# A change to a kernel

A Trainium2 kernel in Tile. Each change is traced through the code before it is run; then its result is given, and at the end why.

## The inputs

From the reference program:

~~~python
kernel_name = 'mk_decoder_postln_d1_seqx_r4_25ef60'
~~~

The reference program's inputs, by name, type and shape:

~~~text
x: float32 [32, 256, 256]
ctx_1024: float32 [32, 256, 256]
L0_attn_W_in: float32 [1024, 256]
L0_attn_b_in: float32 [1024]
L0_attn_conv_w: float32 [512, 1, 3]
L0_attn_conv_b: float32 [512]
L0_attn_W_x: float32 [96, 512]
L0_attn_W_dt: float32 [512, 64]
L0_attn_b_dt: float32 [512]
L0_attn_A_log: float32 [512, 16]
L0_attn_W_out: float32 [256, 512]
L0_attn_b_out: float32 [256]
L0_xattn_w_q: float32 [256, 256]
L0_xattn_b_q: float32 [256]
L0_xattn_w_k: float32 [256, 256]
L0_xattn_b_k: float32 [256]
L0_xattn_w_v: float32 [256, 256]
L0_xattn_b_v: float32 [256]
L0_xattn_w_o: float32 [256, 256]
L0_xattn_b_o: float32 [256]
L0_ffn_w1: float32 [8, 256, 704]
L0_ffn_w3: float32 [8, 256, 704]
L0_ffn_w2: float32 [8, 704, 256]
~~~

## The kernel

This version passes the check below. Parts that the changes do not touch are left out, as marked.

~~~python
from contextlib import ExitStack
import concourse.bass as bass
import concourse.tile as tile
from concourse import mybir
from concourse.masks import make_identity
from concourse._compat import with_exitstack
F32 = mybir.dt.float32
AF = mybir.ActivationFunctionType
ALU = mybir.AluOpType
AX = mybir.AxisListType
PSUM = bass.MemoryType.PSUM
DRAM = bass.MemoryType.DRAM
P = 128
B, L, D = 32, 256, 256
DI, NS, DTR = 512, 16, 64
NDC = DI // P
CHUNK = 64
NL = 8
DL = 16
NQ = NS // NL
GB = 2
STRIP = DL * GB
NBLK = DI // STRIP
NJ = P // STRIP
STEPS = B * NBLK
AHEAD = 3
HBUFS = 6
RING = 6
H, DK = 16, 16
NG = 4
XP = DTR + 1 + 2 * NS
E, FF = 8, 704
NFC = 6
CT = L // E
LANDING = 4.5
PATIENCE = 15.0
MARGIN = 0.5
EPS = 1e-5
class Clock:
    def __init__(self):
        self.at = {"PE": 0.0, "ACT": 0.0, "DVE": 0.0, "POOL": 0.0, "SP": 0.0}
        self.base = 0.0
        self.now = 0.0
    def spend(self, engine, us, after=0.0):
        self.at[engine] = max(self.at[engine], after, self.base) + us
        return self.at[engine] + 0.3
class Chain:
    def __init__(self, gen, lag):
        self.gen, self.lag, self.over = gen, lag, False
        self.ready, self.engine = 0.0, "SP"
    def time(self):
        t = self.ready() if callable(self.ready) else self.ready
        return t if t is None or self.engine != "DVE" else t + MARGIN
    def step(self, clock, base):
        clock.base = base
        try:
            self.ready, self.engine = next(self.gen)
        except StopIteration:
            self.over = True
def in_order(clock, chains):
    while True:
        live = [(c, c.time()) for c in chains if not c.over]
        if not live:
            return
        able = [(max(t, clock.at[c.engine]), t + c.lag, n, c) for n, (c, t) in enumerate(live)
                if t is not None]
        assert able, "no chain can go on"
        first = min(able)
        rivals = [x for x in able if x[3].engine == first[3].engine and x[0] <= first[0] + 0.15]
        start, _, _, c = min(rivals, key=lambda x: x[1:3])
        clock.now = max(clock.now, start)
        c.step(clock, start)
@with_exitstack
def decoder_kernel(ctx: ExitStack, tc: tile.TileContext, a: dict, out: bass.AP):
    nc = tc.nc
    clock = Clock()
    spend = clock.spend
    cpool = ctx.enter_context(tc.tile_pool(name="const", bufs=1))
    dram = ctx.enter_context(tc.tile_pool(name="dram", bufs=1, space=DRAM))
    ident = cpool.tile([P, P], F32, name="ident")
    make_identity(nc, ident)
    power = cpool.tile([P, 2, 1], F32, name="power")
    nc.gpsimd.memset(power, -0.5)
    x2d = dram.tile([B, L, D], F32, name="x2d")
    ph = ctx
    ph.enter_context(tc.manual_schedule())
    wp = ph.enter_context(tc.tile_pool(name="w", bufs=1))
    keep = ph.enter_context(tc.tile_pool(name="keep", bufs=1))
    unit1 = ph.enter_context(tc.tile_pool(name="unit1", bufs=1))
    unit2 = ph.enter_context(tc.tile_pool(name="unit2", bufs=2))
    unit3 = ph.enter_context(tc.tile_pool(name="unit3", bufs=3))
    esp = ph.enter_context(tc.tile_pool(name="esp", bufs=4))
    ldp = ph.enter_context(tc.tile_pool(name="ldp", bufs=AHEAD + 1))
    hp = ph.enter_context(tc.tile_pool(name="hp", bufs=HBUFS))
    small = ph.enter_context(tc.tile_pool(name="small", bufs=4))
    bcd = ph.enter_context(tc.tile_pool(name="bcd", bufs=2, space=DRAM))
    ps_bu = ph.enter_context(tc.tile_pool(name="ps_bu", bufs=1, space=PSUM))
    ps_mm = ph.enter_context(tc.tile_pool(name="ps_mm", bufs=RING, space=PSUM))
    xs, x1s, cts = {}, {}, {}
    def load_x(b):
        xs[b] = unit2.tile([P, 2, D], F32, tag="x", name=f"x_{b}")
        nc.sync.dma_start(xs[b], a["x"][b].rearrange("(t p) d -> p t d", p=P))
        xs_at[b] = clock.now + LANDING
    def load_x1(b):
        x1s[b] = unit2.tile([P, 2, D], F32, tag="x1", name=f"x1_{b}")
        nc.sync.dma_start(x1s[b], a["x"][b].rearrange("(t p) d -> p t d", p=P))
    def load_ctx(b):
        cts[b] = unit1.tile([P, 2, L], F32, tag="ctxT", name=f"ctxT_{b}")
        nc.sync.dma_start(cts[b], a["ctxT"][b].rearrange("(k p) t -> p k t", p=P))
    def weight(name, rows, cols):
        t = wp.tile([P, rows // P, cols], F32, name=name)
        nc.sync.dma_start(t, a[name].rearrange("(k p) c -> p k c", p=P))
        return t
    def column(name, cols):
        t = wp.tile([P, cols], F32, name=name)
        nc.sync.dma_start(t, a[name])
        return t
    def row(name):
        t = wp.tile([P, D], F32, name=name)
        nc.sync.dma_start(t, a[name].partition_broadcast(P))
        return t
    w_in = weight("w_in", D, 2 * DI)
    b_in = column("b_in", 2 * NDC)
    conv_w = column("conv_w", NDC * 3)
    conv_b = column("conv_b", NDC)
    w_x = wp.tile([P, NDC, XP], F32, name="w_x")
    nc.gpsimd.memset(w_x[:, :, DTR : DTR + 1], 0.0)
    src = a["w_x"].rearrange("(k p) c -> p k c", p=P)
    nc.sync.dma_start(w_x[:, :, :DTR], src[:, :, :DTR])
    nc.sync.dma_start(w_x[:, :, DTR + 1 :], src[:, :, DTR:])
    w_dt = wp.tile([DTR + 1, DI], F32, name="w_dt")
    nc.sync.dma_start(w_dt[:DTR], a["w_dt"])
    for c in range(NDC):
        src = a["b_dt"][:, c : c + 1].rearrange("p o -> o p")
        nc.sync.dma_start(w_dt[DTR:, c * P : (c + 1) * P], src)
    one = wp.tile([P, 1], F32, name="one")
    nc.gpsimd.memset(one, 0.0)
    nc.gpsimd.memset(one[DTR : DTR + 1], 1.0)
    a_neg = wp.tile([P, NJ, GB, NDC * NQ], F32, name="a_neg")
    src = a["a_log"].rearrange("(j r g) (k n) -> j g k r n", r=DL, g=GB, n=NL)
    for k in range(NDC * NQ):
        for j in range(NJ):
            for g in range(GB):
                nc.sync.dma_start(a_neg[:, j, g, k : k + 1], src[j, g, k].unsqueeze(2))
    nc.scalar.preload_act_table_set("natural_log_exp_and_others")
    nc.scalar.activation(a_neg, a_neg, AF.Exp)
    nc.vector.tensor_scalar_mul(a_neg, a_neg, -1.0)
    b_out = row("b_out")
    w_k = weight("w_k", D, NG * P)
    b_k = column("b_k", NG)
    w_v = weight("w_v", D, D)
    w_out = weight("w_out", DI, D)
    w_q = weight("w_q", D, NG * P)
    b_q = column("b_q", NG)
    w_o = weight("w_o", D, D)
    b_o = row("b_o")
    b_v = wp.tile([P, 2, 1], F32, name="b_v")
    nc.sync.dma_start(b_v, a["b_v"].rearrange("(k p o) -> p k o", p=P, o=1))
    xpad = keep.tile([P, NDC, L + 2], F32, name="xpad")
    for i in range(2):
        nc.vector.tensor_scalar_mul(xpad[:, :, i], b_in[:, :NDC], -1.0)
    for k in range(3):
        t = small.tile([P, NDC], F32, tag="ln_st", name="tap_b")
# ... lines 164 to 166 left out
    taps = keep.tile([P, NDC * 3, P], F32, name="taps")
# ... lines 168 to 170 left out
    for i in range(3):
        t = keep.tile([P, GB, NQ, L], F32, name=f"da_{i}")
        nc.gpsimd.memset(t, 0.0)
        das.append(t)
    sel_y = keep.tile([P, GB, STRIP], F32, name="sel_y")
    nc.gpsimd.memset(sel_y, 0.0)
    for g in range(GB):
        at = sel_y[:, g].rearrange("p (r g) -> p g r", g=GB)[:, g]
        nc.gpsimd.memset(at, 1.0)
        for base, sign in ((0, 1), (NL - 1, -1)):
# ... lines 181 to 189 left out
    sel_b = keep.tile([XP - NS, NQ, P], F32, name="sel_b")
    nc.gpsimd.memset(sel_b, 0.0)
    nc.gpsimd.affine_select(
# ... lines 193 to 195 left out
        fill=1.0,
        base=-DTR - 1,
        pattern=[[-NL, NQ], [0, DL], [-1, NL]],
        channel_multiplier=1,
    )
    v = keep.tile([P, 2, H, 32], F32, name="v")
    nc.gpsimd.memset(v, 0.0)
    nc.gpsimd.memset(v[:, :, :, DK : DK + 1], 1.0)
    mpad = keep.tile([P, 2, NG, P], F32, name="mpad")
    nc.gpsimd.memset(mpad, 0.0)
    asking = []
    free = [0.0] * RING
    def take(n, rank, t):
        asking.append(rank)
        def when():
            if len(free) < n or min(asking) < rank:
                return None
            return max(t, sorted(free)[n - 1])
        yield when, "PE"
        asking.remove(rank)
        free.sort()
        del free[:n]
    def done(n, t):
        free.extend(n * [t])
    def bank(name):
        return ps_mm.tile([P, 2 * L], F32, tag="mm", name=name)
    bv = unit1.tile([P, 2, P], F32, tag="xT", name="bv")
    nc.vector.tensor_copy(bv, b_v.to_broadcast([P, 2, P]))
    ps = bank("ps_bv")
    for k in range(2):
        nc.tensor.matmul(ps[:, :D], bv[:, k, :], w_o[:, k, :], start=(k == 0), stop=(k == 1))
    nc.vector.tensor_tensor(b_o, ps[:, :D], b_o, ALU.add)
    MM = 0.43
    EV = {1: 0.47, 2: 0.6, 4: 1.06}
    VE = {1: 0.41, 2: 0.69}
    GP = {1: 0.7, 2: 1.27, 4: 2.36}
    def layernorm(tiles, t):
        n = len(tiles)
        mv = small.tile([P, n, 2], F32, tag="ln_mv", name="ln_mv")
        for i, x in enumerate(tiles):
            st = small.tile([P, 6], F32, tag="ln_st", name="ln_st")
            nc.vector.bn_stats(st, x)
            nc.vector.bn_aggr(mv[:, i, :], st)
        yield spend("DVE", 0.6 * n, t), "POOL"
        rstd = small.tile([P, n, 1], F32, tag="ln_rstd", name="ln_rstd")
        nc.gpsimd.tensor_scalar_add(rstd, mv[:, :, 1:2], EPS)
        nc.gpsimd.tensor_tensor(rstd, rstd, power[:, :n, :], ALU.pow)
        off = small.tile([P, n, 1], F32, tag="ln_off", name="ln_off")
# ... lines 244 to 250 left out
        return spend("ACT", 0.6 * n)
    def transposes(src):
        ps = bank("ps_tr").rearrange("p (k t n) -> p k t n", k=2, t=2)
        for k in range(2):
            for t in range(2):
                nc.tensor.transpose(ps[:, k, t, :], src[:, t, k * P : (k + 1) * P], ident)
        return ps.rearrange("p k t n -> p k (t n)"), spend("PE", 0.6)
    def product(name, lefts, rights):
        ps = bank(name).rearrange("p (j n) -> p j n", j=2)
        for j in range(2):
            terms = list(zip(lefts(j), rights(j)))
            for k, (l, r) in enumerate(terms):
                nc.tensor.matmul(ps[:, j, :], l, r, start=(k == 0), stop=(k == len(terms) - 1))
        return ps, spend("PE", 2 * len(terms) * MM)
    def biased(dst, f, bias, ps, c2, first=0):
        for c in (2 * c2, 2 * c2 + 1):
            nc.scalar.activation(
                dst[:, c], ps[:, c % 2], f, bias=bias[:, first + c : first + c + 1]
            )
        return spend("ACT", 2 * EV[1])
    xs_at, xps, dds, sress, bcds, ygs, spread, silus = {}, {}, {}, {}, {}, {}, {}, []
    gated, stored = {}, []
    def exps():
        nc.scalar.preload_act_table_set("natural_log_exp_and_others")
        spend("ACT", 1.28)
    def pre(b):
        yield from take(1, 3, xs_at[b])
        ps, t = transposes(xs.pop(b))
        yield t, "ACT"
        xT = unit1.tile([P, 2, L], F32, tag="xT", name=f"xT_{b}")
# ... lines 281 to 283 left out
        def project(m2):
            return product(
                "ps_in",
                lambda j: [w_in[:, k, (2 * m2 + j) * P : (2 * m2 + j + 1) * P] for k in range(2)],
                lambda j: [xT[:, k, :] for k in range(2)],
            )
# ... lines 290 to 298 left out
        for m2, (ps, t) in enumerate(pss):
# ... lines 300 to 305 left out
        sres = unit3.tile([P, NDC, L], F32, tag="sres", name=f"sres_{b}")
# ... lines 307 to 314 left out
        for c2 in range(2):
            ps, t = product(
                "ps_conv",
                lambda j: [taps[:, 3 * (2 * c2 + j) + k, :] for k in range(3)],
                lambda j: [xpad[:, 2 * c2 + j, k : k + L] for k in range(3)],
            )
            pss.append(ps)
            yield t - 0.3, "PE" if c2 == 0 else "ACT"
        spend("ACT", 1.28)
        u = unit1.tile([P, NDC, L], F32, tag="u", name=f"u_{b}")
        for c2 in range(2):
            t = biased(u, AF.Silu, conv_b, pss[c2], c2)
            done(1, t)
        nc.scalar.activation(sres, sres, AF.Silu)
        spend("ACT", EV[4])
        sress[b] = sres
        while silus:
            silus.pop(0)()
        exps()
        yield from take(1, 3, t)
        ps = bank("ps_x")[:, :L]
        for k in range(NDC):
            nc.tensor.matmul(
                ps[:XP], w_x[:, k, :], u[:, k, :], start=(k == 0), stop=(k == NDC - 1)
            )
        yield spend("PE", NDC * MM), "ACT"
        xp = unit2.tile([P, L], F32, tag="xp", name=f"xp_{b}")
        nc.scalar.activation(xp[:XP], ps[:XP], AF.Identity, bias=one[:XP])
        t = spend("ACT", EV[1])
        done(1, t)
        xps[b] = xp
        bcds[b] = bcd.tile([NS, L], F32, tag="bcd", name=f"bcd_{b}")
# ... lines 347 to 359 left out
        z = unit1.tile([P, NDC, L], F32, tag="delta", name=f"delta_{b}")
        e = unit1.tile([P, NDC, L], F32, tag="e", name=f"ez_{b}")
        for c2, (ps, t) in enumerate(pss):
            cc = slice(2 * c2, 2 * c2 + 2)
            nc.scalar.activation(e[:, cc], ps, AF.Abs)
            nc.scalar.activation(z[:, cc], ps, AF.Relu)
            t = spend("ACT", 2 * EV[2], t)
            done(1, t)
        nc.scalar.activation(e, e, AF.Exp, scale=-1.0)
        yield spend("ACT", EV[4]), "POOL"
        for h in range(2):
            cc = slice(2 * h, 2 * h + 2)
            lost = unit1.tile([P, 2, L], F32, tag="xT", name=f"lost_{b}")
            nc.gpsimd.tensor_scalar(lost, e[:, cc], 1.0, -1.0, op0=ALU.add, op1=ALU.add)
            nc.gpsimd.tensor_tensor(lost, e[:, cc], lost, ALU.subtract)
            nc.gpsimd.tensor_tensor(z[:, cc], z[:, cc], lost, ALU.add)
            yield spend("POOL", 3 * GP[2]), "POOL" if h == 0 else "ACT"
        nc.scalar.activation(e, e, AF.Ln, bias=1.0)
        yield spend("ACT", EV[4]), "POOL"
        nc.gpsimd.tensor_tensor(z, z, e, ALU.add)
        yield spend("POOL", GP[4]), "POOL"
        while b >= 2 and b - 2 not in gated:
            yield lambda: gated.get(b - 2), "SP"
        dds[b] = bcd.tile([2, DI, L], F32, tag="dd", name=f"dd_{b}")
        nc.sync.dma_start(dds[b][0].rearrange("(c p) t -> p c t", p=P), z)
        load_c(b)
        nc.gpsimd.tensor_tensor(u, z, u, ALU.mult)
        t = spend("POOL", GP[4])
        yield t, "SP"
        nc.sync.dma_start(dds[b][1].rearrange("(c p) t -> p c t", p=P), u)
        spread[b] = t + 3.0
    def pres():
        for b in range(B):
            yield from pre(b)
        while silus:
            silus.pop(0)()
    loads, lds_at, c_bcs, b_bcs, das_of, bus, hs = {}, {}, {}, {}, {}, {}, {}
    decayed, recurred, summable = {}, {}, {}
    h_free = [0.0] * HBUFS
    def load_step(i):
        b, k = divmod(i, NBLK)
        t = ldp.tile([P, 2, GB, L], F32, tag="ld", name=f"ld_{b}_{k}")
        for s in range(2):
            src = dds[b][s, k * STRIP : (k + 1) * STRIP].rearrange("(r g) t -> r (g t)", g=GB)
            nc.sync.dma_start(
                t[:, s].rearrange("p g t -> p (g t)"),
                src.unsqueeze(1).to_broadcast([DL, NL, GB * L]),
            )
        loads[i] = t
        lds_at[i] = clock.now + LANDING
    def load_c(b):
        t = unit2.tile([P, NQ, L], F32, tag="c_bc", name=f"c_bc_{b}")
        for q in range(NQ):
            src = bcds[b][q * NL : (q + 1) * NL]
            nc.sync.dma_start(t[:, q], src.unsqueeze(0).to_broadcast([DL, NL, L]))
        c_bcs[b] = t
    def spread_b(b):
        t = ps_bu.tile([P, NQ, L], F32, tag="b_bc", name=f"b_bc_{b}")
        xp = xps.pop(b)
        for q in range(NQ):
            nc.tensor.matmul(t[:, q, :], sel_b[:, q, :], xp[: XP - NS], start=True, stop=True)
        b_bcs[b] = t, spend("PE", NQ * MM)
# ... lines 422 to 440 left out
    def scan():
        for i in range(AHEAD):
            yield lambda: spread.get(0), "SP"
            load_step(i)
        spread_b(0)
        for i in range(STEPS):
            b, k = divmod(i, NBLK)
            if i + AHEAD < STEPS:
                yield lambda: spread.get((i + AHEAD) // NBLK), "SP"
                load_step(i + AHEAD)
            yield max(lds_at[i], b_bcs[b][1], recurred.get(i - 1, 0.0) - 0.3 - MARGIN), "DVE"
            b_bc = b_bcs[b][0]
            for g in range(GB):
                if g:
                    yield t - 0.3 - MARGIN, "DVE"
                bu = ps_bu.tile([P, NQ, L], F32, tag="bu", name="bu")
                nc.vector.tensor_tensor(
                    bu, loads[i][:, 1, g].unsqueeze(1).to_broadcast([P, NQ, L]), b_bc, ALU.mult
                )
                t = spend("DVE", 0.66)
                if g == GB - 1:
                    del loads[i]
                    if k == NBLK - 1 and b + 1 < B:
                        yield t, "PE"
                        spread_b(b + 1)
                t -= 0.3 + MARGIN
                if g == 0:
                    yield lambda: (
                        max(t, decayed[i], min(h_free)) if i in decayed and h_free else None
                    ), "DVE"
                    h_free.sort()
                    del h_free[0]
                    h = hs[i] = hp.tile([P, GB, NQ, L], F32, tag="h", name="h")
                else:
                    yield t, "DVE"
                nc.vector.tensor_tensor_scan(
                    h[:, g].rearrange("p q t -> p (q t)"),
                    das_of[i][:, g].rearrange("p q t -> p (q t)"),
                    bu.rearrange("p q t -> p (q t)"),
                    0.0,
                    op0=ALU.mult,
                    op1=ALU.add,
                )
                t = spend("DVE", 1.17)
            del das_of[i]
            recurred[i] = t
    def weighted():
        for i in range(STEPS):
            yield lambda: recurred.get(i), "POOL"
            c_bc = c_bcs[i // NBLK].unsqueeze(1).to_broadcast([P, GB, NQ, L])
            nc.gpsimd.tensor_tensor(hs[i], hs[i], c_bc, ALU.mult)
            summable[i] = spend("POOL", GP[4])
    def sums():
        for i in range(NJ - 1, STEPS, NJ):
# ... lines 495 to 498 left out
            for g in range(GB):
                for q in range(NQ):
                    for j in range(NJ):
                        nc.tensor.matmul(
                            y[32 * j : 32 * j + 32, :],
                            sel_y[:, g, :],
                            hs[i - NJ + 1 + j][:, g, q, :],
                            start=(g == 0 and q == 0),
                            stop=(g == GB - 1 and q == NQ - 1),
                            tile_position=(0, 32 * j),
                            skip_group_check=True,
                        )
            t = spend("PE", GB * NQ * MM + 0.3)
            h_free.extend(NJ * [t])
            for j in range(NJ):
                del hs[i - j]
            yield t, "DVE"
            if c == 0:
                ygs[b] = unit2.tile([P, NDC, L], F32, tag="yg", name=f"yg_{b}")
            nc.vector.tensor_tensor(ygs[b][:, c, :], y, sress[b][:, c, :], ALU.mult)
            t = spend("DVE", VE[1])
            done(1, t)
            if c == NDC - 1:
                gated[b] = t
    kts, x1Ts, attended, oSs, ending = {}, {}, [], [], []
    def keys():
        for b in range(B):
            load_ctx(b)
            t0 = clock.now + LANDING
            yield lambda: max(t0, attended[-1] if b else 0.0) if len(attended) >= b else None, "PE"
            ctxT = cts.pop(b)
            kT = unit1.tile([P, NG, L], F32, tag="kT", name=f"kT_{b}")
            for g2 in range(2):
                yield from take(1, 4, t0)
                ps, t = product(
                    "ps_qk",
                    lambda j: [
                        w_k[:, k, (2 * g2 + j) * P : (2 * g2 + j + 1) * P] for k in range(2)
                    ],
                    lambda j: [ctxT[:, k, :] for k in range(2)],
                )
                yield t, "ACT"
                t = biased(kT, AF.Identity, b_k, ps, g2)
                done(1, t)
            yield from take(1, 4, t0)
            ps, t = product(
                "ps_v",
                lambda t: [ctxT[:, k, t * P : (t + 1) * P] for k in range(2)],
                lambda t: [w_v[:, k, :] for k in range(2)],
            )
            yield t, "ACT"
            nc.scalar.copy(v[:, :, :, :DK], ps.rearrange("p t (h d) -> p t h d", d=DK))
            t = spend("ACT", EV[2])
            done(1, t)
            kts[b] = kT, t
    def mixes():
        for b in range(B):
            if b >= 2:
                yield lambda: stored[b - 2] + 3.0 if len(stored) >= b - 1 else None, "SP"
            load_x1(b)
            yield clock.now + LANDING, "POOL"
            x1 = x1s[b]
            nc.gpsimd.tensor_tensor(
                x1, x1, b_out.unsqueeze(1).to_broadcast([P, 2, D]), ALU.add
            )
            spend("POOL", GP[2])
            yield lambda: gated.get(b), "PE"
            yield from take(1, 2, gated[b])
            yg = ygs.pop(b)
            ps, t = product(
                "ps_out",
                lambda t: [yg[:, k, t * P : (t + 1) * P] for k in range(NDC)],
                lambda t: [w_out[:, k, :] for k in range(NDC)],
            )
            yield t, "DVE"
            nc.vector.tensor_tensor(x1, ps, x1, ALU.add)
            t = spend("DVE", VE[2])
            done(1, t)
            t = yield from layernorm([x1[:, t, :] for t in range(2)], t)
            yield lambda: None if x1Ts else t, "PE"
            yield from take(1, 2, t)
            ps, t = transposes(x1)
            yield t, "ACT"
            x1T = unit1.tile([P, 2, L], F32, tag="x1T", name=f"x1T_{b}")
            nc.scalar.copy(x1T, ps)
            t = spend("ACT", EV[2])
            done(1, t)
            x1Ts[b] = x1T, t
            yield t, "POOL"
            nc.gpsimd.tensor_tensor(x1, x1, b_o.unsqueeze(1).to_broadcast([P, 2, D]), ALU.add)
            spend("POOL", GP[2])
    def attn(b):
        yield lambda: x1Ts[b][1] if b in x1Ts else None, "PE"
        x1, (x1T, tx) = x1s.pop(b), x1Ts[b]
        qT = unit1.tile([P, NG, L], F32, tag="qT", name=f"qT_{b}")
        for g2 in range(2):
            yield from take(1, 2, tx)
            ps, t = product(
                "ps_qk",
                lambda j: [w_q[:, k, (2 * g2 + j) * P : (2 * g2 + j + 1) * P] for k in range(2)],
                lambda j: [x1T[:, k, :] for k in range(2)],
            )
            yield t, "ACT"
            tq = biased(qT, AF.Identity, b_q, ps, g2)
            done(1, tq)
        del x1Ts[b]
        yield lambda: max(tq, kts[b][1]) if b in kts else None, "PE"
        kT = kts.pop(b)[0]
        def scores(g, left, right):
            ss = [bank("s").rearrange("p (t n) -> p t n", t=2) for _ in range(4)]
            for t in range(2):
                for j in range(4):
                    r = 32 * j
                    nc.tensor.matmul(
                        ss[j][:, t, :],
                        left[r : r + 32, g, t * P : (t + 1) * P],
                        right[r : r + 32, g, :],
                        start=True,
                        stop=True,
                    )
            return ss, spend("PE", 2 * MM + 0.5)
        t = tq
        for g in range(NG):
            yield from take(4, 2, tq)
            ss, ts = scores(g, qT, kT)
            for j, s in enumerate(ss):
                yield ts, "DVE"
                nc.vector.tensor_reduce(mpad[:, :, g, 32 * j + DK], s, AX.X, ALU.max)
                t = spend("DVE", VE[2])
                done(1, t)
        for g2 in range(2):
            yield from take(1, 2, t)
            ps = bank("ps_m").rearrange("p (j t n) -> p j t n", j=2, t=2)
            for j in range(2):
                for n in range(2):
                    nc.tensor.transpose(ps[:, j, n, :], mpad[:, n, 2 * g2 + j, :], ident)
            yield spend("PE", 0.6), "DVE"
            q2 = qT[:, 2 * g2 : 2 * g2 + 2, :]
            nc.vector.tensor_tensor(q2, q2, ps.rearrange("p j t n -> p j (t n)"), ALU.subtract)
            tq = spend("DVE", VE[2])
            done(1, tq)
        def attend(g, ess):
            oT = bank("ps_oT")[:, :L]
            for k in range(2):
                for j in range(4):
                    nc.tensor.matmul(
                        oT[32 * j : 32 * j + 32, :],
                        v[:, k, 4 * g + j, :],
                        ess[j][:, k, :],
                        start=(k == 0),
                        stop=(k == 1),
                        tile_position=(0, 32 * j),
                        skip_group_check=True,
                    )
            return oT, spend("PE", 2 * MM + 0.3)
        last, oS, te = None, None, 0.0
        for g in range(NG + 1):
            if g < NG:
                yield from take(4, 2, tq)
                ss, ts = scores(g, kT, qT)
            if g:
                yield from take(1, 0, te)
                oT, to = attend(g - 1, last)
            if g < NG:
                ess = []
                for s in ss:
                    yield ts, "ACT"
                    es = esp.tile([P, 2, L], F32, tag="es", name="es")
                    nc.scalar.activation(es, s, AF.Exp, scale=1.0 / DK**0.5)
                    ess.append(es)
                    te = spend("ACT", EV[2])
                    done(1, te)
                last = ess
            else:
                attended.append(to)
            if g:
                if g % 2:
                    yield lambda: None if oSs else to, "ACT"
                    oS = unit1.tile([P, 2, L], F32, tag="oT", name="oS")
                else:
                    yield to, "ACT"
                nc.scalar.copy(oS[:, (g - 1) % 2, :], oT)
                t = spend("ACT", EV[1])
                done(1, t)
# ... lines 683 to 685 left out
    def finishes():
        for b in range(B):
            yield from finish(b)
    def finish(b):
        att = unit1.tile([P, 2, H, DK], F32, tag="att", name=f"att_{b}")
        HH = H // 2
        for g2 in range(2):
# ... lines 693 to 702 left out
            rec = small.tile([P, 2, HH, 1], F32, tag="rec", name="rec")
# ... lines 704 to 714 left out
        ps, t = transposes(att.rearrange("p t h d -> p t (h d)"))
        yield t, "ACT"
        aT = unit1.tile([P, 2, L], F32, tag="aT", name=f"aT_{b}")
# ... lines 718 to 721 left out
        ps, t = product(
            "ps_o",
            lambda t: [aT[:, k, t * P : (t + 1) * P] for k in range(2)],
            lambda t: [w_o[:, k, :] for k in range(2)],
        )
# ... lines 727 to 734 left out
    def attns():
        for b in range(B):
            yield from attn(b)
    REST = FF - (NFC - 1) * P
    FOUR = P // CT
    LATE = 2
    UNITS = [
# ... lines 742 to 747 left out
    class Buffers:
        def __init__(self, own):
            self.own, self.units = own, []
            self.free = {"w13": [0.0, 0.0], "w2": [0.0] if own else 3 * [0.0]}
        def w13(self):
            if self.own:
                t = unit2.tile([P, 2, FF], F32, tag="w13", name="w13")
                return [t[:, k] for k in range(2)]
            return [ldp.tile([P, FF], F32, tag="ld", name="w13y") for _ in range(2)]
        def w2(self):
            if self.own:
                t = unit1.tile([P, NFC, D], F32, tag="w2", name="w2")
                return [t[:, :3], t[:, 3:]]
            return [hp.tile([P, 3, D], F32, tag="h", name="w2y") for _ in range(2)]
        def h(self, u, n):
            m = 2 * L // n
            if self.own:
                t = unit1.tile([P, 3 * m, n], F32, tag="h_ff", name=f"h_{u}")
                return [t[:, b * m : b * m + m, :] for b in range(3)]
            return [
                unit1.tile([P, m, n], F32, tag=tag, name=f"h_{tag}_{u}")
                for tag in ("u", "delta", "e")
            ]
        def x(self, u):
            pool, tag = (unit2, "xe") if self.own else (unit3, "sres")
            return pool.tile([P, 2, D], F32, tag=tag, name=f"xe_{u}")
        def xT(self, u):
            tag = "x2T" if self.own else "xT"
            return unit1.tile([P, 2, 2, P], F32, tag=tag, name=f"x2T_{u}")
    def fetches(bufs, kind):
        n = 0
        yield lambda: 0.0 if bufs.own or len(gated) == B else None, "SP"
        while todo or n < len(bufs.units):
            if n == len(bufs.units):
                bufs.units.append(todo.pop(0))
            u = bufs.units[n]
            n += 1
            for which in ("w1", "w3") if kind == "w13" else ("w2",):
                for e in sorted(set(UNITS[u][1])):
                    yield lambda: min(bufs.free[kind]) if bufs.free[kind] else None, "SP"
                    bufs.free[kind].remove(min(bufs.free[kind]))
                    if kind == "w13":
                        t = bufs.w13()
                        for k in range(2):
                            nc.sync.dma_start(t[k], a[which][e, k * P : (k + 1) * P])
                    else:
                        t = bufs.w2()
                        src = a["w2"][e, : 3 * P].rearrange("(k p) d -> p k d", p=P)
                        nc.sync.dma_start(t[0], src)
                        src = a["w2"][e, 3 * P : 5 * P].rearrange("(k p) d -> p k d", p=P)
                        nc.sync.dma_start(t[1][:, :2, :], src)
                        nc.sync.dma_start(t[1][:REST, 2, :], a["w2"][e, 5 * P :])
                    w_tiles[u, which, e] = t
                    w_at[u, which, e] = clock.now + 2 * LANDING
    def rows_of(t, u, j):
        (b, e) = UNITS[u][0][j], UNITS[u][1][j]
        return t[b : b + FOUR, CT * e : CT * (e + 1), :]
    def load_xe(bufs, u):
        xes[u] = bufs.x(u)
        for j in range(2):
            nc.sync.dma_start(xes[u][:, j, :], rows_of(x2d, u, j))
        x_at[u] = clock.now + LANDING
    def input_of(u):
        last = UNITS[u][0][1] + FOUR - 1
        return stored[last] + 3.0 if len(stored) > last else None
    def expert_unit(bufs, u, follower):
# ... lines 814 to 818 left out
        FS = [(e, f) for e in ee for f in range(NFC - 1)] + [(e, NFC - 1) for e in ee]
# ... lines 820 to 824 left out
        ps = bank("ps_xe").rearrange("p (k e n) -> p k e n", k=2, e=2)
# ... lines 826 to 831 left out
        tx = spend("ACT", EV[2])
# ... lines 833 to 848 left out
        def weights(which, b):
            need = [(u, which, FS[m_in * b + i][0]) for i in range(m_in)]
            return lambda: max(w_at[x] for x in need) if all(x in w_at for x in need) else None
        def parts(b):
            if m_in * b + m_in <= len(FS) - len(ee):
                return [(P, 0, m_in)]
            return [(P, 0, m_in - len(ee)), (REST, m_in - len(ee), m_in)]
# ... lines 856 to 871 left out
        def silu():
            for b in range(3):
                for m, i, j in parts(b):
                    nc.scalar.activation(h[b][:m, i:j, :], h[b][:m, i:j, :], AF.Silu)
            th.append(spend("ACT", 2.4))
# ... lines 877 to 929 left out
        for j in range(2):
            nc.sync.dma_start(rows_of(out, u, j), xe[:, j, :])
    def units(bufs):
        n = 0
        while todo or n < len(bufs.units):
            yield lambda: 0.0 if n < len(bufs.units) or not todo else None, "SP"
            if n < len(bufs.units):
                u = bufs.units[n]
                n += 1
                follower = lambda: bufs.units[n] if n < len(bufs.units) else None
                yield from expert_unit(bufs, u, follower)
    load_x(0)
    xs_at[0] = LANDING
    chains = [
        Chain(decays(), -3.0),
        Chain(weighted(), -2.0),
        Chain(scan(), 0.0),
        Chain(sums(), 0.0),
        Chain(mixes(), -3.0),
        Chain(attns(), -3.0),
        Chain(finishes(), -3.0),
        Chain(pres(), 1.0),
        Chain(keys(), 1.5),
    ]
    for own in (True, False):
        bufs = Buffers(own)
        chains += [Chain(fetches(bufs, "w13"), 0.0), Chain(fetches(bufs, "w2"), 0.0)]
        chains += [Chain(units(bufs), 3.0)]
    in_order(clock, chains)
def _laid_out(i):
    import numpy as np
    def heads(w):
        p = np.zeros((H, 32) + w.shape[1:], w.dtype)
        p[:, :DK] = w.reshape((H, DK) + w.shape[1:])
        return p
    def columns(v):
        v = v.reshape(-1, P, int(np.prod(v.shape[1:], dtype=int)))
        return v.transpose(1, 0, 2).reshape(P, -1)
    b_k = heads(i["L0_xattn_b_k"])
    b_k[:, DK] = 1.0
    return {
        "x": i["x"],
        "ctxT": i["ctx_1024"].transpose(0, 2, 1),
        "w_in": i["L0_attn_W_in"].T,
        "b_in": columns(i["L0_attn_b_in"]),
        "conv_w": columns(i["L0_attn_conv_w"]),
        "conv_b": columns(i["L0_attn_conv_b"]),
        "w_x": i["L0_attn_W_x"].T,
        "w_dt": i["L0_attn_W_dt"].T,
        "b_dt": columns(i["L0_attn_b_dt"]),
        "a_log": columns(i["L0_attn_A_log"]),
        "w_out": i["L0_attn_W_out"].T,
        "b_out": i["L0_attn_b_out"],
        "w_q": heads(i["L0_xattn_w_q"]).reshape(NG * P, D).T,
        "b_q": columns(heads(i["L0_xattn_b_q"]).reshape(-1)),
        "w_k": heads(i["L0_xattn_w_k"]).reshape(NG * P, D).T,
        "b_k": columns(b_k.reshape(-1)),
        "w_v": i["L0_xattn_w_v"].T,
        "b_v": i["L0_xattn_b_v"],
        "w_o": i["L0_xattn_w_o"].T,
        "b_o": i["L0_xattn_b_o"],
        "w1": i["L0_ffn_w1"],
        "w3": i["L0_ffn_w3"],
        "w2": i["L0_ffn_w2"],
    }
def kernel(**inputs):
# ... lines 996 to 1000 left out
    for name, v in _laid_out({k: np.asarray(v) for k, v in inputs.items()}).items():
        v = np.ascontiguousarray(v)
        arrays[f"in_{name}"] = v
        aps[name] = nc.dram_tensor(
            f"in_{name}", v.shape, mybir.dt.from_np(v.dtype), kind="ExternalInput"
        ).ap()
    out = nc.dram_tensor("out", (B, L, D), F32, kind="ExternalOutput").ap()
# ... lines 1008 to 1012 left out
~~~

## The check

Each version is built for the chip and then run in the instruction-level simulator with its race detector on. The run must end, and the outputs must be finite and agree with the reference within bounds. A version can fail by a data race, a semaphore race, a deadlock, NaN or inf, wrong values, a read of memory that it has not written, or a refusal by the build. The simulator fills memory that was never written with NaN and refuses most reads of bytes that still belong to an earlier tile. Tile gives a tile its slot at its first write; tiles of one tag take their slots in the order in which the code first writes them, while other ready work may be reordered; a deadlock over slots is found when the kernel is built.

## Change 1, to the kernel above

~~~diff
--- before.py
+++ after.py
@@ -42,8 +42,16 @@
         self.base = 0.0
         self.now = 0.0
     def spend(self, engine, us, after=0.0):
-        self.at[engine] = max(self.at[engine], after, self.base) + us
+        import sys
+        from collections import defaultdict
+        if not hasattr(self,"busy"): self.idle=defaultdict(float); self.busy=defaultdict(float)
+        st_=max(self.at[engine], after, self.base)
+        self.idle[engine,sys._getframe(1).f_lineno]+=st_-self.at[engine]
+        self.busy[engine]+=us
+        self.at[engine] = st_ + us
         return self.at[engine] + 0.3
+TR = []
+VERB = False
 class Chain:
     def __init__(self, gen, lag):
         self.gen, self.lag, self.over = gen, lag, False
@@ -64,11 +72,21 @@
             return
         able = [(max(t, clock.at[c.engine]), t + c.lag, n, c) for n, (c, t) in enumerate(live)
                 if t is not None]
+        if not able:
+            for c,t in live:
+                g=c.gen
+                while g.gi_yieldfrom is not None and hasattr(g.gi_yieldfrom,'gi_frame'): g=g.gi_yieldfrom
+                print(c.gen.gi_code.co_name,g.gi_frame.f_lineno,t)
         assert able, "no chain can go on"
         first = min(able)
         rivals = [x for x in able if x[3].engine == first[3].engine and x[0] <= first[0] + 0.15]
         start, _, _, c = min(rivals, key=lambda x: x[1:3])
         clock.now = max(clock.now, start)
+        nm_=c.gen.gi_code.co_name
+        if TR and 2540<start<2700 and nm_ in TR:
+            g=c.gen
+            while g.gi_yieldfrom is not None and hasattr(g.gi_yieldfrom,'gi_frame'): g=g.gi_yieldfrom
+            print('P',nm_,c.engine,'ready %.1f start %.1f'%(c.time(),start),'line',g.gi_frame.f_lineno)
         c.step(clock, start)
 @with_exitstack
 def decoder_kernel(ctx: ExitStack, tc: tile.TileContext, a: dict, out: bass.AP):
@@ -119,6 +137,19 @@
         t = wp.tile([P, D], F32, name=name)
         nc.sync.dma_start(t, a[name].partition_broadcast(P))
         return t
+    def heads(n):
+        w = wp.tile([P, 2, D], F32, name="w_" + n)
+        src = a["w_" + n].rearrange("(k p) (h c) -> p k h c", p=P, c=32)
+        for k in range(2):
+            dst = w[:, k].rearrange("p (h c) -> p h c", c=DK)
+            nc.sync.dma_start(dst, src[:, k, :, :DK])
+        bias = wp.tile([P, 2], F32, name="b_" + n)
+        for h in range(H):
+            r = DK * (h % 8)
+            j = 32 * (h % 4)
+            src = a["b_" + n][j : j + DK, h // 4 : h // 4 + 1]
+            nc.sync.dma_start(bias[r : r + DK, h // 8 : h // 8 + 1], src)
+        return w, bias
     w_in = weight("w_in", D, 2 * DI)
     b_in = column("b_in", 2 * NDC)
     conv_w = column("conv_w", NDC * 3)
@@ -146,12 +177,10 @@
     nc.scalar.activation(a_neg, a_neg, AF.Exp)
     nc.vector.tensor_scalar_mul(a_neg, a_neg, -1.0)
     b_out = row("b_out")
-    w_k = weight("w_k", D, NG * P)
-    b_k = column("b_k", NG)
+    w_k, b_k = heads("k")
     w_v = weight("w_v", D, D)
     w_out = weight("w_out", DI, D)
-    w_q = weight("w_q", D, NG * P)
-    b_q = column("b_q", NG)
+    w_q, b_q = heads("q")
     w_o = weight("w_o", D, D)
     b_o = row("b_o")
     b_v = wp.tile([P, 2, 1], F32, name="b_v")
@@ -201,8 +230,10 @@
     v = keep.tile([P, 2, H, 32], F32, name="v")
     nc.gpsimd.memset(v, 0.0)
     nc.gpsimd.memset(v[:, :, :, DK : DK + 1], 1.0)
-    mpad = keep.tile([P, 2, NG, P], F32, name="mpad")
-    nc.gpsimd.memset(mpad, 0.0)
+    kT = keep.tile([P, NG, L], F32, name="kT")
+    nc.gpsimd.memset(kT, 1.0)
+    qT = keep.tile([P, NG, L], F32, name="qT")
+    tops = keep.tile([P, 2, H], F32, name="tops")
     asking = []
     free = [0.0] * RING
     def take(n, rank, t):
@@ -215,6 +246,12 @@
         asking.remove(rank)
         free.sort()
         del free[:n]
+    def more(n):
+        if sum(t <= clock.now for t in free) < n or len(asking) > 1 and min(asking) < 2:
+            return 0
+        free.sort()
+        del free[:n]
+        return n
     def done(n, t):
         free.extend(n * [t])
     def bank(name):
@@ -225,7 +262,7 @@
     for k in range(2):
         nc.tensor.matmul(ps[:, :D], bv[:, k, :], w_o[:, k, :], start=(k == 0), stop=(k == 1))
     nc.vector.tensor_tensor(b_o, ps[:, :D], b_o, ALU.add)
-    MM = 0.43
+    MM = 0.47
     EV = {1: 0.47, 2: 0.6, 4: 1.06}
     VE = {1: 0.41, 2: 0.69}
     GP = {1: 0.7, 2: 1.27, 4: 2.36}
@@ -268,7 +305,7 @@
                 dst[:, c], ps[:, c % 2], f, bias=bias[:, first + c : first + c + 1]
             )
         return spend("ACT", 2 * EV[1])
-    xs_at, xps, dds, sress, bcds, ygs, spread, silus = {}, {}, {}, {}, {}, {}, {}, []
+    xs_at, xps, dds, sress, bcds, ygs, us, spread, silus = {}, {}, {}, {}, {}, {}, {}, {}, []
     gated, stored = {}, []
     def exps():
         nc.scalar.preload_act_table_set("natural_log_exp_and_others")
@@ -321,16 +358,20 @@
             pss.append(ps)
             yield t - 0.3, "PE" if c2 == 0 else "ACT"
         spend("ACT", 1.28)
-        u = unit1.tile([P, NDC, L], F32, tag="u", name=f"u_{b}")
+        u = unit2.tile([P, NDC, L], F32, tag="u", name=f"u_{b}")
         for c2 in range(2):
             t = biased(u, AF.Silu, conv_b, pss[c2], c2)
             done(1, t)
+        us[b] = u, t
         nc.scalar.activation(sres, sres, AF.Silu)
         spend("ACT", EV[4])
         sress[b] = sres
         while silus:
             silus.pop(0)()
         exps()
+    def sizes(b):
+        yield lambda: us[b][1] if b in us else None, "PE"
+        u, t = us[b]
         yield from take(1, 3, t)
         ps = bank("ps_x")[:, :L]
         for k in range(NDC):
@@ -388,8 +429,13 @@
         yield t, "SP"
         nc.sync.dma_start(dds[b][1].rearrange("(c p) t -> p c t", p=P), u)
         spread[b] = t + 3.0
+        del us[b]
+    def steps():
+        for b in range(B):
+            yield from sizes(b)
     def pres():
         for b in range(B):
+            yield lambda: 0.0 if len(us) < 2 else None, "PE"
             yield from pre(b)
         while silus:
             silus.pop(0)()
@@ -448,6 +494,18 @@
             if i + AHEAD < STEPS:
                 yield lambda: spread.get((i + AHEAD) // NBLK), "SP"
                 load_step(i + AHEAD)
+            if k==0 or VERB:
+                def where(g):
+                    while g.gi_yieldfrom is not None and hasattr(g.gi_yieldfrom,'gi_frame'): g=g.gi_yieldfrom
+                    return g.gi_frame.f_lineno if g.gi_frame else None
+                print('S',b,k,round(clock.now,1),'free',len(free),{a:round(t-clock.now,1) for a,t in clock.at.items()},[(x.gen.gi_code.co_name,where(x.gen),x.time() and round(x.time()-clock.now,1)) for x in chains if x.gen.gi_frame and not x.over],'hs',len(hs))
+            if i in (16*18,16*22):
+                if i==16*22:
+                    for e_,v_ in sorted(clock.idle.items(),key=lambda x:str(x[0])):
+                        if v_>1: print("IDLE",e_,round(v_/4,2))
+                    print('BUSY',{e_:round(v_/4,1) for e_,v_ in clock.busy.items()})
+                clock.idle.clear(); clock.busy.clear()
+            if i==STEPS-1: print('END1',clock.now)
             yield max(lds_at[i], b_bcs[b][1], recurred.get(i - 1, 0.0) - 0.3 - MARGIN), "DVE"
             b_bc = b_bcs[b][0]
             for g in range(GB):
@@ -457,7 +515,7 @@
                 nc.vector.tensor_tensor(
                     bu, loads[i][:, 1, g].unsqueeze(1).to_broadcast([P, NQ, L]), b_bc, ALU.mult
                 )
-                t = spend("DVE", 0.66)
+                t = spend("DVE", 0.71)
                 if g == GB - 1:
                     del loads[i]
                     if k == NBLK - 1 and b + 1 < B:
@@ -481,7 +539,7 @@
                     op0=ALU.mult,
                     op1=ALU.add,
                 )
-                t = spend("DVE", 1.17)
+                t = spend("DVE", 1.23)
             del das_of[i]
             recurred[i] = t
     def weighted():
@@ -508,7 +566,7 @@
                             tile_position=(0, 32 * j),
                             skip_group_check=True,
                         )
-            t = spend("PE", GB * NQ * MM + 0.3)
+            t = spend("PE", GB * NQ * MM + 0.1)
             h_free.extend(NJ * [t])
             for j in range(NJ):
                 del hs[i - j]
@@ -521,25 +579,31 @@
             if c == NDC - 1:
                 gated[b] = t
     kts, x1Ts, attended, oSs, ending = {}, {}, [], [], []
+    def spread_heads(dst, flat):
+        for g in range(NG):
+            for j in range(4):
+                h = 4 * g + j
+                r = DK * (h % 8)
+                nc.sync.dma_start(dst[32 * j : 32 * j + DK, g, :], flat[r : r + DK, h // 8, :])
     def keys():
         for b in range(B):
             load_ctx(b)
             t0 = clock.now + LANDING
             yield lambda: max(t0, attended[-1] if b else 0.0) if len(attended) >= b else None, "PE"
             ctxT = cts.pop(b)
-            kT = unit1.tile([P, NG, L], F32, tag="kT", name=f"kT_{b}")
-            for g2 in range(2):
-                yield from take(1, 4, t0)
-                ps, t = product(
-                    "ps_qk",
-                    lambda j: [
-                        w_k[:, k, (2 * g2 + j) * P : (2 * g2 + j + 1) * P] for k in range(2)
-                    ],
-                    lambda j: [ctxT[:, k, :] for k in range(2)],
-                )
-                yield t, "ACT"
-                t = biased(kT, AF.Identity, b_k, ps, g2)
-                done(1, t)
+            yield from take(1, 4, t0)
+            ps, t = product(
+                "ps_qk",
+                lambda j: [w_k[:, k, j * P : (j + 1) * P] for k in range(2)],
+                lambda j: [ctxT[:, k, :] for k in range(2)],
+            )
+            yield t, "ACT"
+            flat = unit1.tile([P, 2, L], F32, tag="k_flat", name=f"k_flat_{b}")
+            tk = biased(flat, AF.Identity, b_k, ps, 0)
+            done(1, tk)
+            yield tk, "SP"
+            spread_heads(kT, flat)
+            tk = clock.now + LANDING
             yield from take(1, 4, t0)
             ps, t = product(
                 "ps_v",
@@ -550,7 +614,7 @@
             nc.scalar.copy(v[:, :, :, :DK], ps.rearrange("p t (h d) -> p t h d", d=DK))
             t = spend("ACT", EV[2])
             done(1, t)
-            kts[b] = kT, t
+            kts[b] = max(t, tk)
     def mixes():
         for b in range(B):
             if b >= 2:
@@ -590,53 +654,61 @@
     def attn(b):
         yield lambda: x1Ts[b][1] if b in x1Ts else None, "PE"
         x1, (x1T, tx) = x1s.pop(b), x1Ts[b]
-        qT = unit1.tile([P, NG, L], F32, tag="qT", name=f"qT_{b}")
-        for g2 in range(2):
-            yield from take(1, 2, tx)
-            ps, t = product(
-                "ps_qk",
-                lambda j: [w_q[:, k, (2 * g2 + j) * P : (2 * g2 + j + 1) * P] for k in range(2)],
-                lambda j: [x1T[:, k, :] for k in range(2)],
-            )
-            yield t, "ACT"
-            tq = biased(qT, AF.Identity, b_q, ps, g2)
-            done(1, tq)
+        yield from take(1, 2, tx)
+        ps, t = product(
+            "ps_qk",
+            lambda j: [w_q[:, k, j * P : (j + 1) * P] for k in range(2)],
+            lambda j: [x1T[:, k, :] for k in range(2)],
+        )
+        yield t, "ACT"
+        flat = unit1.tile([P, 2, L], F32, tag="q_flat", name=f"q_flat_{b}")
+        tq = biased(flat, AF.Identity, b_q, ps, 0)
+        done(1, tq)
+        yield tq, "SP"
+        spread_heads(qT, flat)
+        tq = clock.now + LANDING
         del x1Ts[b]
-        yield lambda: max(tq, kts[b][1]) if b in kts else None, "PE"
-        kT = kts.pop(b)[0]
-        def scores(g, left, right):
-            ss = [bank("s").rearrange("p (t n) -> p t n", t=2) for _ in range(4)]
+        yield lambda: max(tq, kts[b]) if b in kts else None, "PE"
+        def scores(heads, left, right, n):
+            ss = [bank("s").rearrange("p (t n) -> p t n", t=2) for _ in heads]
             for t in range(2):
-                for j in range(4):
-                    r = 32 * j
+                for h, s in zip(heads, ss):
+                    g, r = h // 4, 32 * (h % 4)
                     nc.tensor.matmul(
-                        ss[j][:, t, :],
-                        left[r : r + 32, g, t * P : (t + 1) * P],
-                        right[r : r + 32, g, :],
+                        s[:, t, :],
+                        left[r : r + n, g, t * P : (t + 1) * P],
+                        right[r : r + n, g, :],
                         start=True,
                         stop=True,
                     )
-            return ss, spend("PE", 2 * MM + 0.5)
-        t = tq
-        for g in range(NG):
-            yield from take(4, 2, tq)
-            ss, ts = scores(g, qT, kT)
-            for j, s in enumerate(ss):
+            return ss, spend("PE", 2 * MM + 0.2)
+        h = 0
+        while h < H:
+            yield from take(2, 2, tq)
+            n = 2 + more(2 if h % 4 == 0 else 0)
+            ss, ts = scores(range(h, h + n), qT, kT, DK)
+            for s in ss:
                 yield ts, "DVE"
-                nc.vector.tensor_reduce(mpad[:, :, g, 32 * j + DK], s, AX.X, ALU.max)
+                nc.vector.tensor_reduce(tops[:, :, h], s, AX.X, ALU.max)
                 t = spend("DVE", VE[2])
                 done(1, t)
-        for g2 in range(2):
-            yield from take(1, 2, t)
-            ps = bank("ps_m").rearrange("p (j t n) -> p j t n", j=2, t=2)
-            for j in range(2):
-                for n in range(2):
-                    nc.tensor.transpose(ps[:, j, n, :], mpad[:, n, 2 * g2 + j, :], ident)
-            yield spend("PE", 0.6), "DVE"
-            q2 = qT[:, 2 * g2 : 2 * g2 + 2, :]
-            nc.vector.tensor_tensor(q2, q2, ps.rearrange("p j t n -> p j (t n)"), ALU.subtract)
-            tq = spend("DVE", VE[2])
-            done(1, tq)
+                h += 1
+        yield from take(1, 2, t)
+        ps = bank("ps_m")[: 2 * H, :P]
+        nc.tensor.transpose(ps, tops.rearrange("p t h -> p (t h)"), ident)
+        yield spend("PE", 0.2), "ACT"
+        rows = unit1.tile([2 * H, P], F32, tag="rows", name=f"rows_{b}")
+        nc.scalar.activation(rows, ps, AF.Identity, scale=-1.0)
+        t = spend("ACT", 0.35)
+        done(1, t)
+        yield t, "SP"
+        for t in range(2):
+            for g in range(NG):
+                for j in range(4):
+                    h = t * H + 4 * g + j
+                    r = 32 * j + DK
+                    nc.sync.dma_start(qT[r : r + 1, g, t * P : (t + 1) * P], rows[h : h + 1, :])
+        tq = clock.now + LANDING
         def attend(g, ess):
             oT = bank("ps_oT")[:, :L]
             for k in range(2):
@@ -650,17 +722,18 @@
                         tile_position=(0, 32 * j),
                         skip_group_check=True,
                     )
-            return oT, spend("PE", 2 * MM + 0.3)
+            return oT, spend("PE", 2 * MM + 0.15)
         last, oS, te = None, None, 0.0
         for g in range(NG + 1):
-            if g < NG:
-                yield from take(4, 2, tq)
-                ss, ts = scores(g, kT, qT)
-            if g:
-                yield from take(1, 0, te)
-                oT, to = attend(g - 1, last)
-            if g < NG:
-                ess = []
+            ess = []
+            while g < NG and len(ess) < 4:
+                yield from take(2, 2, tq)
+                n = 2 + more(0 if ess else 2)
+                h = 4 * g + len(ess)
+                ss, ts = scores(range(h, h + n), kT, qT, DK + 1)
+                if g and not ess:
+                    yield from take(1, 0, te)
+                    oT, to = attend(g - 1, last)
                 for s in ss:
                     yield ts, "ACT"
                     es = esp.tile([P, 2, L], F32, tag="es", name="es")
@@ -668,8 +741,10 @@
                     ess.append(es)
                     te = spend("ACT", EV[2])
                     done(1, te)
-                last = ess
-            else:
+            last, before = ess, last
+            if g == NG:
+                yield from take(1, 2, te)
+                oT, to = attend(g - 1, before)
                 attended.append(to)
             if g:
                 if g % 2:
@@ -766,7 +841,7 @@
                 return [t[:, b * m : b * m + m, :] for b in range(3)]
             return [
                 unit1.tile([P, m, n], F32, tag=tag, name=f"h_{tag}_{u}")
-                for tag in ("u", "delta", "e")
+                for tag in ("delta", "e", "k_flat")
             ]
         def x(self, u):
             pool, tag = (unit2, "xe") if self.own else (unit3, "sres")
@@ -937,6 +1012,7 @@
                 u = bufs.units[n]
                 n += 1
                 follower = lambda: bufs.units[n] if n < len(bufs.units) else None
+                print('unit',u,'at',round(clock.now,1), len(recurred)/16)
                 yield from expert_unit(bufs, u, follower)
     load_x(0)
     xs_at[0] = LANDING
@@ -949,6 +1025,7 @@
         Chain(attns(), -3.0),
         Chain(finishes(), -3.0),
         Chain(pres(), 1.0),
+        Chain(steps(), 0.5),
         Chain(keys(), 1.5),
     ]
     for own in (True, False):
@@ -956,6 +1033,7 @@
         chains += [Chain(fetches(bufs, "w13"), 0.0), Chain(fetches(bufs, "w2"), 0.0)]
         chains += [Chain(units(bufs), 3.0)]
     in_order(clock, chains)
+    print('END2',clock.at)
 def _laid_out(i):
     import numpy as np
     def heads(w):
~~~

### Trace

1. The diff, hunk by hunk.
 - `spend`, `in_order`, `scan`, `units`, the last line: bookkeeping and prints.
 - `heads(n)`: packed `w_k`, `w_q` `[P,2,256]` and biases `[P,2]`.
 - `kT`, `qT`, `tops` become single `keep` tiles; `mpad` goes.
 - `more(n)`: takes extra banks without yielding.
 - Cost constants change, which shifts the emission order.
 - `pre` is split: `sizes(b)` runs in a new chain `steps`; `u` gets two slots; `us` links the two; `pres` waits for `len(us) < 2`.
 - `keys`/`attn`: packed projections, `k_flat`/`q_flat`, `spread_heads` DMAs; the row maxima go through `tops`, one transpose, `rows` and DMAs into `qT`.
 - Scores run in pairs or fours of banks.
 - Late unit `h` tiles use tags `delta`, `e`, `k_flat`.

2. Host code. The new unpack has nine names (`xs_at, xps, dds, sress, bcds, ygs, us, spread, silus`) and eight dicts plus a list, so nine values. The print in `scan` reads `chains`, which is assigned before `in_order` runs. `x.time() and round(...)` tolerates None. `clock.idle` exists after the first `spend`. These parts are harmless.

3. Are the head slices right? `_laid_out` pads head h to 32 columns; `(h c)` with c=32 and `[:DK]` takes the 16 real ones, packed at column 16h. For h=5, the bias source is row 32, column 1, and the destination is row 80, column 0. `spread_heads` reads `flat[80:96, 0]` into partitions 32..47 of g=1. This agrees with `g, r = h // 4, 32 * (h % 4)`.

4. Is any row of `qT` read unwritten? The first scores use n=DK: rows r..r+15, written by `spread_heads`. The second use DK+1: row r+16 comes from `rows`, for both t. `kT` was set to 1.0 by its memset, so its row r+16 is one. The product gives q·k minus the row maximum. `tops` has all 32 columns written before the transpose `[128,32] -> [32,128]`, and the row index t*16+h matches the DMA source. WAR between batches on `kT` and `qT` is tracked by Tile's access history. These values close.

5. PSUM. `take(2)` plus `more(2)` keeps at most four score banks. `more` returns 0 unless enough banks in `free` are already released at `clock.now`, and `done` returns one per evicted bank. The pair loop takes 2+2 or 4 banks, so `len(ess)` reaches exactly 4. Between pairs `attend` takes one of the six. With `ess` empty and `g` nonzero, `last` holds the previous group's four `es` tiles, and those are consumed before new `es` tiles are written. This closes.

6. Now the split of `pre`. The kernel runs under `manual_schedule()`, and the code guards reuses whose release comes from another chain (`h_free`, `None if x1Ts`, `None if oSs`, for example). Which guards did the old sequence give implicitly? `sres` is `unit3`, three slots. Its last reader is in `sums`: `nc.vector.tensor_tensor(ygs[b][:, c, :], y, sress[b][:, c, :], ALU.mult)`, after which `gated[b]` is set. Before, `pre(b+1)` could not start until `pre(b)` passed `while b >= 2 and b - 2 not in gated`. When `sres_{b+1}` was written, `sres_{b-2}` had therefore been read in emitted order. Live tiles: b-1, b, b+1, which is three.

7. After the change that wait sits in `sizes(b)`. `pre(b+1)` only needs `len(us) < 2`, with `us[b]` deleted at the end of `sizes(b)`. `pre(b+1)` therefore starts with `us = {b}`, once `sizes(b-1)` ended, which implies only `gated[b-3]`. Unless a left-out line of `pre` waits for more, live tiles at the write of `sres_{b+1}`: b-2, b-1, b, b+1. That would be four in three slots.

8. Trips by number. `pre(0)`, `pre(1)` run, so `us={0,1}`. `sizes(0)` ends and `pre(2)` runs. `sizes(1)` has no gate; after it `pre(3)` may run, and `sres_3` needs the slot of `sres_0`, released only after the last `sums` reader of batch 0. Possibly batch 0's scan is done by then. The next trip does not depend on that luck: `sizes(2)` waits for `gated[0]`, then has only two DMAs and one POOL multiply left. `us={3}`, and `pre(4)` is eligible. `sres_4` needs `sres_1`, released at `gated[1]`, a full batch later: 16 steps of 2*(0.71+1.23) us on DVE, about 62 us. `pre(4)` has a few products and evictions and a lag of only 1.0, so unless a left-out line of `pre` holds it, it likely reaches its `sres` write well inside that time.

9. Does this only stall, or close a cycle? The final `nc.scalar.activation(sres, sres, AF.Silu)` is on ACT; whichever engine makes the first write, ACT stands behind it. ACT is strict FIFO by the Trainium skill's PSUM page. Batch 1's remaining steps need decay tiles `das_of[i]`; `das` has three, and their producer lines in `decays` are left out, though `exps()` keeps the exponential table on ACT for them. The DVE reader of `sres_1` needs the scans, which need those decays. With decays emitted behind the blocked ACT write, ACT waits for DVE and DVE waits for ACT.

10. Is there a guard in the unprinted lines? Lines 300 to 305 and 307 to 314 of `pre` are left out, and the diff does not touch them. The old order needed none there, and the printed lines show none.

11. A second place of the same kind: `lost` in `sizes(b)` uses `unit1` tag `xT`, while `pre(b+1)` holds `xT_{b+1}` across the yields of its projections. If `lost_b` is first written between them, POOL waits for matmuls emitted later, and those may wait for ACT evictions queued behind `Ln` of `e`, which waits for POOL. Before, one chain ran both in sequence, so this was impossible. No printed line excludes it now.

12. A third: late units write `k_flat` once `len(gated) == B`, but `keys` for batch 31 waits for `attended[30]`. This depends on timing.

13. Weighing. Arithmetic, rows and banks close. A `sres` overrun, if no left-out line of `pre` guards it, would be met about when batch 4 is prepared and follow from the moved wait; the `xT` overlap may come sooner, and the `k_flat` one comes last. All three end as a slot deadlock found at build. The remaining doubt is a guard in left-out lines of `pre` or slack in the emission order. The forecast is a deadlock.

Verdict before the run: it deadlocks (chance of passing: 23 in 100).

### Result

The version deadlocked.

~~~text
DeadlockException: Deadlock detected!
Tile lost_2_819 (needed by I-820, InstTensorScalarPtr from kernel.py::414) is waiting for a slot of tag 'xT' of pool 'unit1' (bufs=1); all of that tag's slots are held by xT_3_752.
Tile ld_1_2_954 (needed by I-955, InstDMACopy from kernel.py::450) is waiting for a slot of tag 'ld' of pool 'ldp' (bufs=4); all of that tag's slots are held by ld_0_14_870, ld_0_15_888, ld_1_0_905, ld_1_1_938.
If the tiles on a line above must be live at the same time, raise bufs= for their tag or give some of them another tag.
  line 1086, in kernel: with tile.TileContext(nc) as tc:
~~~

## Trying a fix

Step 11 found it: `lost_2_819` of `sizes(2)` wants the one `xT` slot that `xT_3_752` of `pre(3)` holds; the `ld_1_2_954` line likely follows. Drop the scratch tile, since `e` can hold the rounded value. Steps 7 and 12 suspect the same slip for `sres` and `k_flat`.

~~~diff
--- before.py
+++ after.py
@@ -411,8 +411,7 @@
         for h in range(2):
             cc = slice(2 * h, 2 * h + 2)
-            lost = unit1.tile([P, 2, L], F32, tag="xT", name=f"lost_{b}")
-            nc.gpsimd.tensor_scalar(lost, e[:, cc], 1.0, -1.0, op0=ALU.add, op1=ALU.add)
-            nc.gpsimd.tensor_tensor(lost, e[:, cc], lost, ALU.subtract)
-            nc.gpsimd.tensor_tensor(z[:, cc], z[:, cc], lost, ALU.add)
+            nc.gpsimd.tensor_tensor(z[:, cc], z[:, cc], e[:, cc], ALU.add)
+            nc.gpsimd.tensor_scalar(e[:, cc], e[:, cc], 1.0, -1.0, op0=ALU.add, op1=ALU.add)
+            nc.gpsimd.tensor_tensor(z[:, cc], z[:, cc], e[:, cc], ALU.subtract)
             yield spend("POOL", 3 * GP[2]), "POOL" if h == 0 else "ACT"
         nc.scalar.activation(e, e, AF.Ln, bias=1.0)
@@ -436,5 +435,5 @@
     def pres():
         for b in range(B):
-            yield lambda: 0.0 if len(us) < 2 else None, "PE"
+            yield lambda: 0.0 if len(us) < 2 and (b < 3 or b - 3 in gated) else None, "PE"
             yield from pre(b)
         while silus:
@@ -841,6 +840,6 @@
                 return [t[:, b * m : b * m + m, :] for b in range(3)]
             return [
-                unit1.tile([P, m, n], F32, tag=tag, name=f"h_{tag}_{u}")
-                for tag in ("delta", "e", "k_flat")
+                pool.tile([P, m, n], F32, tag=tag, name=f"h_{tag}_{u}")
+                for pool, tag in ((unit2, "u"), (unit1, "delta"), (unit1, "e"))
             ]
         def x(self, u):
~~~

No printed `xT` tile is now asked for by `sizes`. `sres_b` follows `gated[b - 3]`, so three slots suffice, and late units use tags whose earlier users have ended. With `r = e + 1` rounded, `r - 1` is exact and `Ln` sees the same argument; only the order of two additions in `z` changes. No tile or slot is added. Left-out lines of `pre` may share another tag with `sizes`, and the shifted emission order may expose a bank or slot cycle. Chance of passing: 77 in 100.

The patched version passed the check.

The run confirms that the patched version passes with no `lost` tile; it was not run on a chip. The patch cures the fault for the check and keeps the split into `sizes` and `pre`. The `gated[b - 3]` guard may add more order than needed, and it gives up some of the lead of `pre`. Neither it nor the return to tag `u` is proven necessary.

## Why change 1 failed

A tag with `bufs=1` gives no second tile a slot until its holder is released, and the build is stuck when the holder's last use needs work that waits behind the next tile's first write. The message gives the one slot and its holder. The calls of `project` that read `xT_3` lie in left-out lines of `pre`, so the path that held its release up, as step 11 sketches it, is inferred. Before the change one chain ran both uses in sequence: each batch finished with its `xT` before `lost` took the slot, and the next batch came after both.

On a chip. The build stops while the instructions are being ordered, so no program exists and nothing reaches a chip.

The trace in hindsight. Step 11 held the real cause, but only as a possibility. Steps 7 to 9 led with `sres`, which the message does not name, and step 13 put it beside the `xT` overlap.

Step 13's "All three end as a slot deadlock" is more than the runs bear out. For `sres`, steps 8 and 9 rest on a clock estimate of when `pre(4)` writes its tile and on lines left out of `pre`. The 62 us recounts correctly (16 × 3.88), but it does not settle that order. Step 8 also miscounts what `sizes(2)` has left after `gated[0]`: `load_c(b)` issues one DMA for each of `NQ` = 2, so there are four DMAs, not two; the forecast does not turn on it.

The result settles the `xT` doubt at batches 2 and 3. The patched version guards `sres` and takes late units off `k_flat` in the same run, so that run does not show whether either of those places would have failed alone.

To carry over. When one sequential generator is split into two interleaved chains, list every tag whose reuse rested on the old order, whatever its `bufs`, and check that no holder of a slot needs, for its last use, work that waits behind the tile that asks for that slot.
